# A change to a kernel

A Trainium2 kernel in Tile. Each change is traced through the code before it is run; then its result is given, and at the end why.

## The inputs

From the reference program:

~~~python
kernel_name = 'mk_gnn_ffn_d2_gnn_r16_4c6610'
~~~

The reference program's inputs, by name, type and shape:

~~~text
x: float32 [3125, 256]
src: int32 [103125]
dst: int32 [103125]
L0_gnn_W1: float32 [256, 256]
L0_gnn_al1: float32 [256]
L0_gnn_ar1: float32 [256]
L0_gnn_b1: float32 [256]
L0_gnn_W2: float32 [256, 256]
L0_gnn_al2: float32 [256]
L0_gnn_ar2: float32 [256]
L0_gnn_b2: float32 [256]
L0_gnn_W3: float32 [256, 256]
L0_gnn_al3: float32 [256]
L0_gnn_ar3: float32 [256]
L0_gnn_b3: float32 [256]
L0_ffn_gate_w: float32 [256, 16]
L0_ffn_gate_b: float32 [16]
L0_ffn_w1: float32 [16, 256, 512]
L0_ffn_w2: float32 [16, 256, 512]
L0_ffn_w3: float32 [16, 512, 256]
L1_gnn_W: float32 [256, 256]
L1_gnn_M: float32 [256, 256]
L1_ffn_W1: float32 [256, 1024]
L1_ffn_b1: float32 [1024]
L1_ffn_Wg: float32 [1024, 8]
L1_ffn_bg: float32 [8]
L1_ffn_Wd: float32 [8, 1024, 256]
L1_ffn_bd: float32 [8, 256]
~~~

## The kernel

This version passes the check below. Parts that the changes do not touch are left out, as marked.

~~~python
from contextlib import ExitStack
import math
import concourse.bass as bass
import concourse.tile as tile
from concourse import mybir
from concourse.bass import ds
from concourse.masks import make_identity
from concourse._compat import with_exitstack
F32 = mybir.dt.float32
F16 = mybir.dt.float16
BF16 = mybir.dt.bfloat16
I32 = mybir.dt.int32
# ... lines 13 to 15 left out
OP = mybir.AluOpType
AX = mybir.AxisListType
PSUM = bass.MemoryType.PSUM
DRAM = bass.MemoryType.DRAM
P = 128
N = 3125
NT = 25
LAST = N - (NT - 1) * P
NP = NT * P
D = 256
# ... lines 26 to 44 left out
    with tc.tile_pool(name="edges", bufs=1) as ep, \
# ... lines 46 to 50 left out
        key = ep.tile([EP, ET], F32, name="key")
# ... lines 52 to 60 left out
        with tc.tile_pool(name="eps", bufs=2, space=PSUM) as pp:
# ... lines 62 to 117 left out
        with tc.tile_pool(name="oh", bufs=2) as op_, \
             tc.tile_pool(name="ctb", bufs=2) as cp, \
             tc.tile_pool(name="acc", bufs=1, space=PSUM) as ap_, \
# ... lines 121 to 129 left out
                    acc = ap_.tile([P, 4, 512], F32, name="acc")
# ... lines 131 to 176 left out
    with tc.tile_pool(name="ln", bufs=1) as one, tc.tile_pool(name="lnw", bufs=3) as wp, \
# ... lines 178 to 194 left out
    ps = pp.tile([P, D], F32, name="ps_m")
# ... lines 196 to 199 left out
    for j, to in enumerate((el, er)):
# ... lines 201 to 206 left out
    at = wp.tile([P, n, e], F32, name="fm_at")
    nc.vector.tensor_tensor(at, p, m[:, :, None].to_broadcast([P, n, e]), op=OP.is_equal)
    places = iota[:, None, :].to_broadcast([P, n, e])
    nc.vector.tensor_tensor(at, at, places, op=OP.mult)
    i = wp.tile([P, n], F32, name="fm_i")
    nc.vector.tensor_reduce(i, at, AX.X, OP.min)
    hot = wp.tile([P, n, e], F32, name="fm_hot")
# ... lines 214 to 226 left out
    with tc.tile_pool(name="gw", bufs=1) as cp, tc.tile_pool(name="gh", bufs=2) as hp:
# ... lines 228 to 242 left out
        with tc.tile_pool(name="g0", bufs=1) as p0, tc.tile_pool(name="g0w", bufs=2) as wp, \
# ... lines 244 to 250 left out
        with tc.tile_pool(name="gr", bufs=1) as rp, tc.tile_pool(name="gb", bufs=2) as bp, \
# ... lines 252 to 280 left out
                    acc = op_.tile([P, D + 1], F32, name="acc")
# ... lines 282 to 312 left out
    with tc.tile_pool(name="e1", bufs=1) as cp, tc.tile_pool(name="ew", bufs=2) as ep, \
# ... lines 314 to 319 left out
        with tc.tile_pool(name="egw", bufs=2) as wp, tc.tile_pool(name="egp", bufs=1, space=PSUM) as pp:
# ... lines 321 to 338 left out
        with tc.tile_pool(name="ep1", bufs=3, space=PSUM) as pp, \
# ... lines 340 to 368 left out
def sum_layer(tc, x, xnT, ct, w, m):
    nc = tc.nc
    with tc.tile_pool(name="s1", bufs=1) as cp, tc.tile_pool(name="sb", bufs=3) as bp, \
# ... lines 372 to 404 left out
    row = cp.tile([nh, P], F32, name="t_b1r")
    nc.scalar.dma_start(row, b1.rearrange("(k p) -> k p", p=P))
    col = cp.tile([P, nh], F32, name="t_b1")
    with tc.tile_pool(name="tp0", bufs=1, space=PSUM) as pp:
        ps = pp.tile([P, nh], F32, name="ps_b1")
# ... lines 410 to 412 left out
def top1_layer(tc, x, xnT, iota, weights, out):
# ... lines 414 to 416 left out
    with tc.tile_pool(name="th", bufs=2) as hp, tc.tile_pool(name="ts", bufs=2) as wp, \
         tc.tile_pool(name="tph", bufs=2, space=PSUM) as pp, \
         tc.tile_pool(name="tpg", bufs=2, space=PSUM) as pg, \
# ... lines 420 to 455 left out
SUBS = NX0 * (CAP0 - EACH * P) // SHARE
BETWEEN = 5
CAP1 = 1024
SLOTS = (N + NX1 * (P - 1)) // P
# ... lines 460 to 464 left out
def counters(tc, cp):
    nc = tc.nc
    before = cp.tile([P, P], BF16, name="before")
    nc.gpsimd.memset(before, 1.0)
    nc.gpsimd.affine_select(before, before, pattern=[[1, P]], compare_op=OP.is_gt, fill=0.0, base=0,
                            channel_multiplier=-1)
    every = cp.tile([P, P], BF16, name="every")
    nc.gpsimd.memset(every, 1.0)
    return before, every
def table(nc, pool, behind, func):
    one = pool.tile([P, 1], F32, name="table")
    nc.scalar.activation(one, behind[:, 0:1], func, scale=0.0, bias=1.0)
def keep_warm(nc, ps, held, rows, times):
    for _ in range(times):
        nc.tensor.matmul(ps, held, rows, start=True, stop=True)
def independent(tc, group, made):
    tc.declare_no_dep(made.ins, group=group, reason="rows of different tokens")
    tc.add_to_no_dep_group(group, made.ins)
class Router:
    def __init__(self, tc, cp, ident, eps, iota, count, rows, sums, gate_w, gate_b, table):
        nc = self.nc = tc.nc
# ... lines 486 to 491 stand in the diff
        nc.sync.dma_start(self.gb, spread(gate_b, NX0))
        spare = cp.tile([P, D], F32, name="spare")
        nc.gpsimd.memset(spare, 0.0)
        for q in range(0, CAP0, P):
            nc.sync.dma_start(sums[NP + q:NP + q + P], spare)
        self.real = cp.tile([P, NT], F32, name="real")
        nc.gpsimd.memset(self.real, 1.0)
        nc.gpsimd.affine_select(self.real, self.real, pattern=[[-P, NT]], compare_op=OP.is_gt, fill=0.0, base=N,
# ... lines 500 to 502 left out
        self.pre = cp.tile([P, NT + 1, NX0], BF16, name="pre0")
# ... lines 504 to 510 left out
    def group(self, wp, rp, pp, x, t0, n):
        tc, nc = self.tc, self.nc
        tiles = range(t0, t0 + n)
        mv = wp.tile([P, n, 2], F32, name="g_mv")
        rstd = wp.tile([P, 2, n], F32, name="g_rstd")
        own = []
# ... lines 517 to 526 left out
        def gate():
            pz = pp.tile([P, n, NX0], F32, name="ps_z")
            for i, t in enumerate(tiles):
                row = rp.tile([P, ROW0], F32, name="row")
# ... lines 531 to 541 left out
        def send():
# ... lines 543 to 548 left out
            if t0 + n == NT - 1:
                table(nc, wp, m2, AF.Sqrt)
            nc.vector.tensor_scalar(wt[:, 0], m2, 1.0, None, op0=OP.add)
            nc.vector.reciprocal(wt[:, 0], wt[:, 0])
            nc.vector.tensor_tensor(wt[:, 1], m2, wt[:, 0], op=OP.mult)
            sel = wp.tile([P, n, NX0], BF16, name="g_sel")
# ... lines 555 to 565 stand in the diff
            for j, hot in enumerate((hot1, hot2)):
                nc.vector.tensor_tensor(hot, hot, place, op=OP.mult)
                tf = wp.tile([P, n], F32, name="g_tf")
                nc.vector.tensor_reduce(tf, hot, AX.X, OP.add)
                nc.vector.tensor_tensor(to[:, j], tf, self.off[:, t0:t0 + n], op=OP.add)
            for i, t in enumerate(tiles):
                other = rp.tile([P, ROW0], F32, name="row2")
# ... lines 573 to 580 left out
    def finish(self, cp, pp, over):
# ... lines 582 to 589 left out
        own = cp.tile([1, NX0], F32, name="more_own")
# ... lines 591 to 595 left out
        table = self.table
# ... lines 597 to 599 left out
        last = cp.tile([1, SUBS], F32, name="more_last")
        nc.gpsimd.iota(last, pattern=[[0, SUBS // 2], [SHARE, 2]], base=NX0 * NP, channel_multiplier=0,
                       allow_small_or_imprecise_dtypes=True)
# ... lines 603 to 615 left out
def routed_experts(tc, x, room, ident, rows, sums, places, w1, w2, w3, load):
# ... lines 617 to 619 left out
    with tc.tile_pool(name="rw", bufs=3) as ep, tc.tile_pool(name="rx", bufs=2) as xp, \
         tc.tile_pool(name="rs", bufs=2) as sp, tc.tile_pool(name="ry", bufs=3) as yp, \
# ... lines 622 to 637 left out
        def fetch(e, behind):
            a = ep.tile([P, KD, HID0], F32, name="w1")
            b = ep.tile([P, KD, HID0], F32, name="w2")
            o = op_.tile([P, nh, D], F32, name="w3")
            if 0 < e < 3:
                for to in (a, b, o):
                    nc.gpsimd.tensor_copy(to[:, 0, 0:1], behind)
            dma = (nc.sync if 0 < e < 3 else nc.scalar).dma_start
            dma(a, w1[e].rearrange("(k p) h -> p k h", p=P))
            dma(b, w2[e].rearrange("(k p) h -> p k h", p=P))
            dma(o, w3[e].rearrange("(k p) f -> p k f", p=P))
            return a, b, o
# ... lines 650 to 757 left out
def routed_top1(tc, x, xnT, ident, iota, count, weights, rows, out, over):
    nc = tc.nc
    before, every = count
    (a, b1, (g, fold), gb), (d, bd) = weights
    nh = HID1 // P
    with tc.tile_pool(name="u1", bufs=1) as cp:
# ... lines 764 to 769 left out
        real = cp.tile([P, NT], F32, name="real")
        nc.gpsimd.memset(real, 1.0)
        nc.gpsimd.affine_select(real, real, pattern=[[-P, NT]], compare_op=OP.is_gt, fill=0.0, base=N,
                                channel_multiplier=-1)
        off = cp.tile([P, NT], F32, name="off")
        nc.vector.tensor_scalar(off, real, -float(NX1 * NP), float(NX1 * NP), op0=OP.mult, op1=OP.add)
        pre = cp.tile([P, NT + 1, NX1], BF16, name="pre")
        nc.vector.memset(pre[:, 0], 0.0)
        table = cp.tile([1, 2, SLOTS], I32, name="table")
        warm = cp.tile([P, P], F32, name="warm")
        nc.gpsimd.memset(warm, 0.0)
        rest = cp.tile([1, 1], I32, name="rest")
        end = cp.tile([1, 4, 2 * NX1], F32, name="end")
        nc.vector.memset(end, 0.0)
        with tc.tile_pool(name="uh", bufs=2) as hp, tc.tile_pool(name="uw", bufs=2) as wp, \
# ... lines 785 to 813 left out
                sel = wp.tile([P, nt, NX1], BF16, name="sel")
# ... lines 815 to 825 left out
                to = wp.tile([P, nt], I32, name="to")
# ... lines 827 to 833 left out
                    row = rp.tile([P, ROW1], F32, name="row")
# ... lines 835 to 912 left out
        def pools(stack, bufs):
            return [stack.enter_context(tc.tile_pool(name=name, bufs=b, **kw)) for name, b, kw in (
# ... lines 915 to 921 left out
PAIR = 2 * P
GROUPS = [(c, min(PAIR, N - c)) for c in range(0, N, PAIR)]
# ... lines 924 to 926 left out
FINISH = [(0, 20), (2, 16), (4, 4), (5, 16)]
TERMS = 18
EARLIER = 16
# ... lines 930 to 949 stand in the diff
    w, al, ar, b = layers[i]
    we = cp.tile([P, KD, D + 2], F32, name="we")
    at = cp.tile([P, 2, D], F32, name="wa")
    bt = cp.tile([P, D], F32, name="wb")
    if behind is not None:
        for to in (we[:, 0], at[:, 0], at[:, 1], bt):
            nc.gpsimd.tensor_copy(to[:, 0:1], behind)
    nc.sync.dma_start(at[:, 0], spread(al, D))
    nc.sync.dma_start(at[:, 1], spread(ar, D))
    nc.sync.dma_start(we[:, :, :D], w.rearrange("(k p) f -> p k f", p=P))
    def products(behind=None):
        nc.sync.dma_start(bt, spread(b, D))
        junk = one.tile([P, D], F32, name="wjunk")
        if behind is not None:
            nc.vector.tensor_copy(junk[:, 0:1], behind)
        for k in range(KD):
            for j in range(2):
                nc.vector.scalar_tensor_tensor(junk, we[:, k, :D], 1.0, at[:, j], op0=OP.mult, op1=OP.mult,
                                               accum_out=we[:, k, D + j:D + j + 1])
    return we, bt, products
# ... lines 970 to 972 left out
def block(big, d=D):
    return big.tile([P, NT * ROW], F32, name="big")[:, :NT * d].rearrange("p (t d) -> p t d", d=d)
class Sources:
    def __init__(self, tc, big, small):
        self.nc = tc.nc
        self.h = block(big, ROW)
        self.rho = self.h[:, :, D + 1]
        self.lr = small.tile([P, 2, NT], F32, name="lr")
        for to in (self.h[:, NT - 1], self.lr[:, :, NT - 1]):
            self.nc.gpsimd.memset(to, 0.0)
    def put(self, pp, t, r, xTs, w, at=()):
        self.keep(t, r, self.multiply(pp, r, xTs, w, at))
    def multiply(self, pp, r, xTs, w, at=()):
        nc, pss = self.nc, []
        for i, xT in enumerate(xTs):
            ps = at[i] if i < len(at) else pp.tile([P, D + 2], F32, name="ps_m")
            for k in range(KD):
                nc.tensor.matmul(ps[:r], xT[:, k], w[:, k], start=(k == 0), stop=(k == KD - 1))
            pss.append(ps)
        return pss
    def keep(self, t, r, pss):
        nc, n = self.nc, len(pss)
        for i, ps in enumerate(pss):
            nc.vector.tensor_scalar(self.lr[:r, :, t + i], ps[:r, D:], -HELD, HELD, op0=OP.max, op1=OP.min)
        nc.scalar.activation(self.h[:r, t:t + n, D], self.lr[:r, 0, t:t + n], AF.Exp, scale=0.2)
        nc.scalar.activation(self.rho[:r, t:t + n], self.lr[:r, 0, t:t + n], AF.Exp, scale=0.8)
        for i, ps in enumerate(pss):
            nc.scalar.activation(self.h[:r, t + i, :D], ps[:r, :D], AF.Copy, scale=self.h[:r, t + i, D:D + 1])
def dense_attention(tc, dram, counts, x_in, big, ident, eps, layers, src, dst, rows, high, make_router, over, count):
    nc = tc.nc
    with tc.tile_pool(name="dw", bufs=1) as cp, tc.tile_pool(name="dwl", bufs=2) as wl, \
# ... lines 1004 to 1006 left out
        with tc.tile_pool(name="dp", bufs=6) as pmp, tc.tile_pool(name="ds", bufs=2) as sp, \
             tc.tile_pool(name="dpa", bufs=2, space=PSUM) as ap_, \
# ... lines 1009 to 1038 left out
            turned = ap_.tile([P, 2, CHUNK], F32, name="acc")
            made = ap_.tile([P, 2, CHUNK], F32, name="acc")
# ... lines 1041 to 1064 left out
            for a, (c, n) in enumerate(GROUPS):
# ... lines 1066 to 1073 left out
                later = turn(a + 1) if a + 1 < len(GROUPS) else None
# ... lines 1075 to 1078 left out
            def terms(now, a):
                c, n = GROUPS[a]
                ps = pp.tile([P, PAIR], F32, name="ps_m")
                for q in range(0, n, P):
                    nc.tensor.transpose(ps[:, q:q + P], now.lr[:, 1, (c + q) // P:(c + q) // P + 1].to_broadcast([P, P]),
                                        ident)
                tau = sp.tile([P, PAIR], F32, name="tau")
                nc.scalar.activation(tau[:, :n], ps[:, :n], AF.Exp, scale=-0.8)
                return tau
            def onward_steps(at, y, t, r, name, nxt, w, save):
                held = {}
                def turn():
                    ps = pp.tile([P, KD, P], F32, name="ps_m")
                    for k in range(KD):
                        nc.tensor.transpose(ps[:, k, :r], y()[:r, k * P:(k + 1) * P], ident[:r, :r])
                    yT = held["yT"] = sp.tile([P, KD, P], F32, name=name)
                    nc.scalar.activation(yT[:, :, :r], ps[:, :, :r], AF.Relu)
                def multiply():
                    ps, = nxt.multiply(pp, r, [held["yT"][:, :, :r]], w)
                    raw = raws[0].tile([P, D + 2], F32, name="raw", bufs=2)
                    nc.scalar.copy(raw[:r], ps[:r])
                    held["ps"] = [raw]
# ... lines 1101 to 1117 stand in the diff
                    zp = third.enter_context(tc.tile_pool(name="rop", bufs=1, space=PSUM))
# ... lines 1119 to 1147 stand in the diff
                    ahead = list(pairs[a + 1]) if i == 0 and a + 1 < len(GROUPS) else []
                    ready = []
                    tau = tau_next or terms(now, a)
                    acc = ap_.tile([P, 2, CHUNK], F32, name="acc")
                    rest = []
                    if last:
                        for q, t, r in tiles:
                            xi = sp.tile([P, D], F32, name=f"y{q // P}")
                            nc.sync.dma_start(xi[:r], x_in[t * P:t * P + r])
# ... lines 1157 to 1168 stand in the diff
                            locator.find(FIND.index((a, s)) + 1, kp, tau[:, 0:1])
                        later.sort(key=lambda e: e[0])
                        while later and later[0][0] <= s:
                            later.pop(0)[1]()
                        if n <= P // 2:
                            if s % SOME == 0:
                                m = min(SOME, NT - s)
                                few = sp.tile([P, SOME, n], F32, name="few")
                                nc.vector.tensor_tensor(few[:, :m], tau[:, None, :n].to_broadcast([P, m, n]),
                                                        now.rho[:, s:s + m, None].to_broadcast([P, m, n]), op=OP.max)
                                nc.vector.tensor_tensor(few[:, :m], few[:, :m], edges[:, s:s + m, :n], op=OP.mult)
                            at = s % 2 * (P // 2)
# ... lines 1181 to 1190 stand in the diff
                        while ready and ready[0][0] <= s:
# ... lines 1192 to 1202 stand in the diff
                            now_apart.pop(0)[1]()
# ... lines 1204 to 1210 stand in the diff
                            ready.append((s + 2, ahead.pop(0)))
                    def divide(tiles=tiles, acc=acc, rest=rest, b=bt_i, last=last):
                        col = sp.tile([P, 2], F32, name="col")
                        nt, r0 = len(tiles), tiles[0][2]
# ... lines 1215 to 1224 left out
                        for j, (q, t, r) in enumerate(tiles):
                            if last:
                                to, add = y_out[:r, t], rest[j][:r]
                            else:
                                y = sp.tile([P, D], F32, name=f"y{j}")
                                rest.append(y)
                                to, add = y[:r], b[:r]
# ... lines 1232 to 1268 stand in the diff
                what()
            router.finish(wp, zp, over)
            ps = pp.tile([4, P], F32, name="ps_m")
# ... lines 1272 to 1274 left out
            ps = pp.tile([1, 4], F32, name="ps_m")
# ... lines 1276 to 1291 left out
        ps = pp.tile([P, KD, P], F32, name="ps_n")
# ... lines 1293 to 1295 left out
def dense_sum(tc, x, xnT, counts, ws, wm, ident, eps, total):
    nc = tc.nc
    with tc.tile_pool(name="s1", bufs=1) as cp, tc.tile_pool(name="sb", bufs=4) as bp, \
# ... lines 1299 to 1303 left out
        for t0, n in PIECES:
            normalised(nc, yp, tp, x, t0, n, xnT, ident, eps)
            for t in range(t0, t0 + n):
                ps = mp.tile([P, D], F32, name="ps_m")
# ... lines 1308 to 1311 left out
        later = []
# ... lines 1313 to 1316 left out
            acc = po.tile([P, 2, 2, D], F32, name="acc")
# ... lines 1318 to 1338 left out
        row = cp.tile([P, 1], F32, name="seen_row")
# ... lines 1340 to 1342 left out
        ps = mp.tile([1, 1], F32, name="ps_m")
        nc.tensor.matmul(ps, row, ones, start=True, stop=True)
# ... lines 1345 to 1365 left out
    col = cp.tile([P, nh], F32, name="t_b1")
# ... lines 1367 to 1374 left out
WIN = 5
BATCH = 8
HALF = BATCH // 2
TW = 2
# ... lines 1379 to 1381 left out
ER = 25
# ... lines 1383 to 1393 left out
        self.ident = ident
        self.room, self.used = room, 7 * NT * PAIR
        self.low = cp.tile([P, BATCHES, BATCH * TW, 2], F16, name="low")
        self.key = cp.tile([P, BATCHES, BATCH * TW, 2], F16, name="key")
        self.low32 = cp.tile([P, BATCHES, ACT_OH], F32, name="low32")
        for to in (self.low, self.key):
            nc.gpsimd.memset(to[:, BATCHES - 1], 0.0)
        rows = E // (NHEAD * ER)
        whole = self.take(NHEAD * ER, I32)
# ... lines 1403 to 1420 left out
        self.edges = [self.take(2 * RE, I32).rearrange("p (u e) -> p u e", u=2) for _ in range(PARTS)]
        self.work = [self.take(P * TW, F32) for _ in range(3)]
        self.whole = [self.take(P * TW, I32) for _ in range(2)]
        self.less, self.rows = less, rows
        def find(j, pp, behind=None):
# ... lines 1426 to 1457 left out
        at = self.used
        self.used += -(-size // 4) * 4
        return self.room[:, at:at + size].bitcast(dtype)
    def finish(self, j, pp, behind=None):
# ... lines 1462 to 1477 left out
        for of, to in ((low, self.low), (rel, self.key)):
            ps = pp.tile([P, TW, P], F32, name="ps_m")
# ... lines 1480 to 1487 left out
class Counter:
    def __init__(self, tc, cp, op, at, counts):
        nc = self.nc = tc.nc
        self.low, self.low32, self.key, self.op, self.counts = at.low, at.low32, at.key, op, counts
# ... lines 1492 to 1497 left out
        self.made = {}
        end = GROUPS[-1][1]
        nc.gpsimd.memset(counts_of(counts, len(GROUPS) - 1)[:, :, end:end + end % 2], 0.0)
    def make(self, batch, act, behind=None):
        nc, op = self.nc, self.op
        tiles = TW * min(BATCH, N // WIN - batch * BATCH)
# ... lines 1504 to 1513 left out
        for to, iota, of, i in ((ohk, self.iota_k, self.key, 0), (ohs, self.iota_s, self.low, act)):
# ... lines 1515 to 1520 left out
        self.made[batch] = ohs, ohk
# ... lines 1522 to 1533 left out
    def keep(self, acc, d0, m):
        nc, end = self.nc, d0 + m * WIN
        cut = min(end, (d0 // PAIR + 1) * PAIR)
        whole, part = divmod(cut - d0, WIN)
        to = counts_of(self.counts, d0 // PAIR)
# ... lines 1539 to 1543 left out
        if cut < end:
            over = counts_of(self.counts, d0 // PAIR + 1)
            rest = (WIN - part) % WIN
            if rest:
                nc.scalar.copy(over[:, :, :rest], acc[:, whole, :, part:])
            after = m - whole - (1 if rest else 0)
            if after:
                nc.scalar.copy(over[:, :, rest:rest + after * WIN].rearrange("p s (u d) -> p u s d", u=after),
                               acc[:, m - after:m])
# ... lines 1553 to 1567 stand in the diff
        self.hot = at.take(FEW * P, F32).rearrange("p (t j) -> p t j", j=P)
        small = self.small = self.cp.tile([P, 32], F32, name="apart_small")
        one, base, cnt, pair = small[:, 0:1], small[:, 1:2], small[:, 2:8], small[:, 8:18]
        nc.gpsimd.memset(one, 1.0)
        nc.vector.tensor_scalar(rel[w], at.edges[0][w, 0], at.mine[w, 0:1], None, op0=OP.subtract)
        for r in range(WIN + 1):
            nc.vector.scalar_tensor_tensor(junk[w], rel[w], float(r), one[w].to_broadcast([PW, RE]), op0=OP.is_lt,
# ... lines 1575 to 1582 left out
    def rank(self, pp, numbers):
        nc, small = self.nc, self.small
        heavy, upto = (small[:, 18 + j * FEW // 2:18 + (j + 1) * FEW // 2].bitcast(BF16) for j in range(2))
# ... lines 1586 to 1590 left out
        ps = pp.tile([P, FEW], F32, name="ps_m")
        nc.tensor.matmul(ps, self.before, heavy, start=True, stop=False)
        nc.tensor.matmul(ps, self.every, upto, start=False, stop=True)
        yield
        far = small[:, 24:24 + FEW]
        nc.vector.tensor_scalar(far, heavy, -float(2 * P * FEW), float(2 * P * FEW), op0=OP.mult, op1=OP.add)
        nc.vector.tensor_tensor(self.key, ps, far, op=OP.add)
        nc.vector.tensor_scalar(far, ps, float(P - 1), None, op0=OP.is_gt)
        much = self.top[:, 3:4]
        nc.vector.tensor_reduce(much, far, AX.X, OP.max)
        nc.vector.tensor_reduce(far[:, 0:1], self.ends[:, :FEW, 1], AX.X, OP.max)
        nc.vector.scalar_tensor_tensor(much, far[:, 0:1], float(OWN + HEAVY), much, op0=OP.is_gt, op1=OP.max)
# ... lines 1603 to 1610 stand in the diff
        self.numbers = numbers
        self.hots(self.hot)
        rest = small[:, :2 * FEW].rearrange("p (t u) -> p t u", u=2)
        nc.vector.tensor_scalar(rest[:, :, 0], self.ends[:, :FEW, 0], float(OWN), None, op0=OP.add)
        nc.vector.tensor_scalar(rest[:, :, 1], self.ends[:, :FEW, 1], -float(OWN), None, op0=OP.add)
        yield
        ps = pp.tile([P, 2], F32, name="ps_m")
        for t in range(FEW):
            nc.tensor.matmul(ps, self.hot[:, t], rest[:, t], start=(t == 0), stop=(t == FEW - 1))
        yield
# ... lines 1621 to 1710 stand in the diff
    empty0 = cp.tile([P, CAP0 // P, ROW0], F32, name="empty0")
    nc.gpsimd.memset(empty0, 0.0)
    nc.gpsimd.iota(empty0[:, :, D], pattern=[[P, CAP0 // P]], base=SPARE, channel_multiplier=1,
                   allow_small_or_imprecise_dtypes=True)
    empty1 = cp.tile([P, ROW1], F32, name="empty1")
    nc.gpsimd.memset(empty1, 0.0)
    nc.gpsimd.iota(empty1[:, HID1 + D:HID1 + D + 1], pattern=[[0, 1]], base=SPARE, channel_multiplier=1,
                   allow_small_or_imprecise_dtypes=True)
    to = [(rows0[e * NP:e * NP + CAP0].rearrange("(q p) f -> p q f", p=P), empty0) for e in range(NX0)]
    for e in range(NX1):
        for h in (0, CAP1 // 2):
            to.append((rows1[e * NP + h:e * NP + h + CAP1 // 2].rearrange("(q p) f -> p q f", p=P),
                       empty1[:, None, :].to_broadcast([P, CAP1 // 2 // P, ROW1])))
    to.append((rows1[NX1 * NP:], empty1))
    to.append((rows0[NX0 * NP:], empty0[:, 0]))
    return [lambda o=o, i=i: nc.sync.dma_start(o, i) for o, i in to], [empty0[:, 0, 0:1], empty1[:, 0:1]]
@with_exitstack
def routed(ctx: ExitStack, tc: tile.TileContext, i: dict, out: bass.AP, over):
    nc = tc.nc
    const = ctx.enter_context(tc.tile_pool(name="const", bufs=1))
    dram = ctx.enter_context(tc.tile_pool(name="dram", bufs=1, space=DRAM))
# ... lines 1732 to 1734 left out
    rows = dram.tile([NX1 * NP + P, ROW1], F32, name="rows1")
    sums = dram.tile([NP + CAP0, D], F32, name="sums0")
    layers = [[i[f"L0_gnn_{n}{j}"] for n in ("W", "al", "ar", "b")] for j in (1, 2, 3)]
    big = ctx.enter_context(tc.tile_pool(name="big", bufs=2))
    early = ctx.enter_context(tc.tile_pool(name="early", bufs=1))
    more = early.tile([1, 3, SUBS], I32, name="more")
    with tc.tile_pool(name="counts", bufs=1) as kp:
# ... lines 1742 to 1745 left out
        with tc.tile_pool(name="s0", bufs=1) as sp:
# ... lines 1747 to 1828 left out
~~~

## The check

Each version is built for the chip and then run in the instruction-level simulator with its race detector on. The run must end, and the outputs must be finite and agree with the reference within bounds. A version can fail by a data race, a semaphore race, a deadlock, NaN or inf, wrong values, a read of memory that it has not written, or a refusal by the build. The simulator fills memory that was never written with NaN and refuses most reads of bytes that still belong to an earlier tile. Tile gives a tile its slot at its first write; tiles of one tag take their slots in the order in which the code first writes them, while other ready work may be reordered; a deadlock over slots is found when the kernel is built.

## Change 1, to the kernel above

~~~diff
--- before.py
+++ after.py
@@ -486,6 +486,7 @@
         self.table = table
         self.tc, self.ident, self.eps, self.iota, self.rows, self.sums = tc, ident, eps, iota, rows, sums
         self.before, self.every = count
+        self.sent = 0
         self.gw = cp.tile([P, KD, NX0], F32, name="gate_w")
         nc.sync.dma_start(self.gw, gate_w.rearrange("(k p) e -> p k e", p=P))
         self.gb = cp.tile([P, NX0], F32, name="gate_b")
@@ -555,11 +556,13 @@
             both = wp.tile([P, n, NX0], F32, name="g_both")
             nc.vector.tensor_tensor(both, hot1, hot2, op=OP.add)
             nc.vector.tensor_tensor(sel, both, self.real[:, t0:t0 + n, None].to_broadcast([P, n, NX0]), op=OP.mult)
-            for i, t in enumerate(tiles):
-                nc.vector.tensor_tensor(self.pre[:, t + 1], self.pre[:, t], sel[:, i], op=OP.add)
+            k = self.sent
+            self.sent += n
+            for i in range(n):
+                nc.vector.tensor_tensor(self.pre[:, k + i + 1], self.pre[:, k + i], sel[:, i], op=OP.add)
             rank = pp.tile([P, n, NX0], F32, name="ps_z")
             nc.tensor.matmul(rank, self.before, sel, start=True, stop=False)
-            nc.tensor.matmul(rank, self.every, self.pre[:, t0:t0 + n], start=False, stop=True)
+            nc.tensor.matmul(rank, self.every, self.pre[:, k:k + n], start=False, stop=True)
             place = wp.tile([P, n, NX0], F32, name="g_place")
             nc.vector.tensor_tensor(place, rank, self.first[:, None, :].to_broadcast([P, n, NX0]), op=OP.add)
             to = wp.tile([P, 2, n], I32, name="g_to")
@@ -930,20 +933,18 @@
 EARLY = 8
 SOME = 6
 ROW = D + 2
-APART = 2
-FEW = 2 * APART
+SKIP = [0, 2, 1]
+FEW = 4
 OWN = 38
 HEAVY = 20
-SLOTS_OF = [(FEW, HEAVY)] + [(t, OWN) for t in range(FEW)]
 BATCH_OF = 4
-BATCHES_OF = [(t, k, min(BATCH_OF, n - k)) for t, n in SLOTS_OF for k in range(0, n, BATCH_OF)]
-RING = 5
-LANDED = 19.0
+RANK = [(5, 0), (5, 4), (5, 6), (5, 9), (5, 14), (5, 17), (6, 8)]
 FETCH = 11
-BEGIN = 0
-RANK = [(5, 0), (5, 4), (5, 6), (5, 9), (5, 14), (5, 17), (6, 8)]
-EVERY = 1.31
-STEP, LAST_STEP = 0.976, 0.25
+RING = [0, 5, 3]
+LANDED = [0.0, 19.0, 22.0]
+EVERY = [0.0, 1.31, 1.9]
+STEP = [0.0, 0.976, 1.0]
+LAST_STEP = 0.25
 HELD = 64.0
 def attention_weights(tc, cp, one, layers, i, behind=None):
     nc = tc.nc
@@ -1101,17 +1102,27 @@
                 def keep():
                     nxt.keep(t, r, held["ps"])
                     if save:
-                        save.save(nxt, t, r)
+                        save(nxt, t, r)
                 return [(at, turn), (at + 1, multiply), (at + 4, keep)]
             third = ExitStack()
             later = []
             tau_next = None
             now_step = [0]
-            raws, soon = [None], []
+            raws, soon, stays = [None], [], []
             fills = []
             for i in range(3):
                 last = i == 2
                 bt_i = bt
+                if last:
+                    nxt, we_n = None, None
+                else:
+                    nxt = Sources(tc, big, small)
+                    we_n, bt, products = attention_weights(tc, wl, cp, layers, i + 1, now.rho[:, NT - 1:])
+                    products()
+                apart_now, now_apart, fixed = SKIP[i] > 0, [], i == 1
+                if apart_now and not stays:
+                    stays.append(tc.tile_pool(name="hk", bufs=1))
+                    apart.stay(third.enter_context(stays[0]), pp)
                 if last:
                     wp = third.enter_context(tc.tile_pool(name="ro", bufs=2))
                     rp = third.enter_context(tc.tile_pool(name="ror", bufs=4))
@@ -1119,29 +1130,38 @@
                     router = make_router(third.enter_context(tc.tile_pool(name="roc", bufs=1)))
                     y_out = block(big)
                     nc.gpsimd.memset(y_out[:, NT - 1], 0.0)
-                    nxt, we_n = None, None
-                else:
-                    nxt = Sources(tc, big, small)
-                    we_n, bt, products = attention_weights(tc, wl, cp, layers, i + 1, now.rho[:, NT - 1:])
-                    products()
-                apart_now, now_apart = i == 1, []
+                hold, hq = ExitStack(), None
                 if apart_now:
-                    hold = ExitStack()
                     hp = hold.enter_context(tc.tile_pool(name="hp", bufs=1))
                     raws[0] = hp
-                    hq = hold.enter_context(tc.tile_pool(name="hq", bufs=1, space=PSUM))
-                    def finished(t, acc, b=bt_i, nxt=nxt, w=we_n):
+                    if fixed:
+                        hq = hold.enter_context(tc.tile_pool(name="hq", bufs=1, space=PSUM))
+                    def finished(t, acc, b=bt_i, nxt=nxt, w=we_n, i=i, hp=hp):
                         col = hp.tile([P, 1], F32, name="apart_col", bufs=2)
-                        nc.vector.tensor_scalar(col, acc[:, D:], 1e-30, None, op0=OP.max)
-                        nc.vector.reciprocal(col, col)
-                        nc.vector.scalar_tensor_tensor(acc[:, :D], acc[:, :D], col, b, op0=OP.mult, op1=OP.add)
-                        soon.extend(onward_steps(now_step[0] + 1, lambda: acc, t, P, "yT1", nxt, w, None))
-                    now_apart += apart.events(finished)
+                        apart.pinned(lambda: nc.vector.tensor_scalar(col, acc[:, D:], 1e-30, None, op0=OP.max))
+                        apart.pinned(lambda: nc.vector.reciprocal(col, col))
+                        to, add = (acc[:, :D], b) if i < 2 else (y_out[:, t], y_out[:, t])
+                        apart.pinned(lambda: nc.vector.scalar_tensor_tensor(to, acc[:, :D], col, add, op0=OP.mult,
+                                                                            op1=OP.add))
+                        if i < 2:
+                            soon.extend(onward_steps(now_step[0] + 1, lambda: acc, t, P, "yT1", nxt, w,
+                                                     lambda *of: apart.save(of[0], i + 1, *of[1:])))
+                        elif t % 2:
+                            steps = router.group(wp, rp, zp, y_out, t - 1, 2)
+                            start = now_step[0] + 1
+                            start += max(0, 15 - start % NT) if start % NT < 18 else NT + 15 - start % NT
+                            soon.extend(zip((start, start + 2, start + 5), steps))
+                    now_apart += apart.events(i, hq, finished)
+                    if last:
+                        for t in range(2 * SKIP[i]):
+                            nc.sync.dma_start(y_out[:, t], x_in[t * P:(t + 1) * P])
+                            nc.gpsimd.tensor_tensor(y_out[:, t], y_out[:, t], bt_i, op=OP.add)
                 order = ExitStack()
-                if apart_now:
+                if fixed:
                     order.enter_context(tc.manual_schedule())
+                apart.last = [] if apart_now and not fixed else None
                 for a, (c, n) in enumerate(GROUPS):
-                    if apart_now and a < APART:
+                    if a < SKIP[i]:
                         continue
                     tiles = [(q, (c + q) // P, min(P, n - q)) for q in range(0, n, P)]
                     edges = counts_of(counts, a)
@@ -1157,12 +1177,12 @@
                             nc.gpsimd.tensor_tensor(xi[:r], xi[:r], bt_i[:r], op=OP.add)
                             rest.append(xi)
                     for s in range(NT):
-                        now_step[0] = (a - APART) * NT + s
-                        if s == (EARLIER if apart_now else TERMS):
+                        now_step[0] = (a - SKIP[i]) * NT + s
+                        if s == (EARLIER if fixed else TERMS):
                             if a + 1 < len(GROUPS):
                                 tau_next = terms(now, a + 1)
                             else:
-                                tau_next = None if last else terms(nxt, 0 if apart_now else APART)
+                                tau_next = None if last else terms(nxt, SKIP[i + 1])
                         if i == 0 and (a, s) in FINISH:
                             locator.finish(FINISH.index((a, s)) + 1, pp)
                         if i == 0 and (a, s) in FIND:
@@ -1181,10 +1201,11 @@
                             nc.tensor.matmul(acc[at:at + n, 0, :D + 1], few[:, s % SOME], now.h[:, s, :D + 1], start=(s < 2),
                                              stop=(s >= NT - 2))
                         else:
-                            of = (s + FEW) % NT if last and a == 0 else s
+                            of = (s + (2 * SKIP[i - 1] if i and a == SKIP[i] else 0)) % NT
                             pm = pmp.tile([P, PAIR], F32, name="pm")
-                            nc.vector.scalar_tensor_tensor(pm[:, :n], tau[:, :n], now.rho[:, of:of + 1],
-                                                           edges[:, of, :n], op0=OP.max, op1=OP.mult)
+                            apart.pinned(lambda: nc.vector.scalar_tensor_tensor(
+                                pm[:, :n], tau[:, :n], now.rho[:, of:of + 1], edges[:, of, :n], op0=OP.max,
+                                op1=OP.mult))
                             for j, (q, t, r) in enumerate(tiles):
                                 nc.tensor.matmul(acc[:r, j, :D + 1], pm[:, q:q + r], now.h[:, of, :D + 1], start=(s == 0),
                                                  stop=(s == NT - 1))
@@ -1192,11 +1213,9 @@
                             counter.add(kp, ready.pop(0)[1])
                         if i == 0 and (a, s) in prepare:
                             prepare[a, s]()
-                        if apart_now and (a, s) == (APART, BEGIN):
-                            apart.begin(hp, hq, pp, now.lr)
-                        if apart_now and (a, s) == (APART, FETCH):
-                            for b in range(RING):
-                                apart.fetch(b)
+                        if apart_now and (a, s) == (SKIP[i], FETCH):
+                            apart.begin(i, hp, pp, now.lr)
+                        soon.sort(key=lambda e: e[0])
                         while soon and soon[0][0] <= now_step[0]:
                             soon.pop(0)[1]()
                         while now_apart and now_apart[0][0] <= now_step[0]:
@@ -1204,7 +1223,7 @@
                         if s == 2 and fills:
                             for e in empties:
                                 nc.gpsimd.tensor_scalar(e, tau[:, 0:1], 0.0, None, op0=OP.mult)
-                        if s % 8 == 2 and fills:
+                        if s % 6 == 2 and fills:
                             fills.pop(0)()
                         if ahead and s % 3 == 0:
                             counter.make(ahead[0], ACT_OH, tau[:, 0:1] if a == 0 and s < 6 else None)
@@ -1232,37 +1251,36 @@
                             nc.vector.scalar_tensor_tensor(to, acc[:r, j, :D], col[:r, j:j + 1], add, op0=OP.mult,
                                                            op1=OP.add)
                     later = [(at - NT, what) for at, what in later]
-                    sooner = 2 if a == len(GROUPS) - 2 else 5 if i == 0 and a == len(GROUPS) - 1 else 0
+                    sooner = 2 if a == len(GROUPS) - 2 else 5 if not last and a == len(GROUPS) - 1 else 0
                     later.append((8 - sooner, divide))
                     if last:
                         norm, gate, send = router.group(wp, rp, zp, y_out, tiles[0][1], len(tiles))
                         later += [(9 - sooner, norm), (11 - sooner, gate), (14 - sooner, send)]
                     for j, (q, t, r) in enumerate(tiles if not last else []):
-                        def onward(j=j, t=t, r=r, rest=rest, nxt=nxt, w=we_n, save=(i == 0)):
+                        def onward(j=j, t=t, r=r, rest=rest, nxt=nxt, w=we_n, i=i):
                             ps = pp.tile([P, KD, P], F32, name="ps_m")
                             for k in range(KD):
                                 nc.tensor.transpose(ps[:, k, :r], rest[j][:r, k * P:(k + 1) * P], ident[:r, :r])
                             yT = sp.tile([P, KD, P], F32, name=f"yT{j}")
                             nc.scalar.activation(yT[:, :, :r], ps[:, :, :r], AF.Relu)
                             nxt.put(pp, t, r, [yT[:, :, :r]], w)
-                            if save:
-                                apart.save(nxt, t, r)
-                        if a < len(GROUPS) - 1 if apart_now else sooner == 5:
+                            apart.save(nxt, i + 1, t, r)
+                        if i == 1 - (a == len(GROUPS) - 1):
                             later += onward_steps(10 + 3 * j - sooner, lambda j=j, rest=rest: rest[j], t, r, f"yT{j}", nxt, we_n,
-                                                  None if apart_now else apart)
+                                                  lambda *of, i=i: apart.save(of[0], i + 1, *of[1:]))
                         else:
-                            later.append((10 + 3 * j, onward))
+                            later.append((10 + 3 * j - sooner, onward))
                     if i == 0 and a == 1:
-                        fills, empties = spare_rows(tc, cp, *rows)
+                        fills, empties = spare_rows(tc, lp, *rows)
                 if i == 0:
                     first.close()
                 for _, what in now_apart:
                     what()
                 for _, what in soon:
                     what()
+                soon.clear()
                 order.close()
-                if apart_now:
-                    hold.close()
+                hold.close()
                 nc.vector.tensor_reduce(top[:, i:i + 1], now.lr, AX.XY, OP.max, apply_absolute_value=True)
                 now = nxt
             for _, what in later:
@@ -1553,15 +1571,25 @@
 class Apart:
     def __init__(self, tc, cp, dram, locator, before, every, ident, top):
         nc = self.nc = tc.nc
+        self.tc = tc
         self.cp, self.dram, self.locator, self.ident, self.top = cp, dram, locator, ident, top
         self.before, self.every = before, every
         self.ends = cp.tile([P, FEW + 1, 2], F32, name="ends")
         self.key = cp.tile([P, FEW], F32, name="heavy_key")
-        self.width = sum(n for _, n in SLOTS_OF)
+        self.width = HEAVY + FEW * OWN
         self.who = cp.tile([P, self.width], I32, name="apart_who")
-        self.table = dram.tile([N, ROW], F32, name="apart_rows")
-    def save(self, sources, t, r):
-        self.nc.sync.dma_start(self.table[t * P:t * P + r], sources.h[:r, t])
+        self.tables = [dram.tile([N, ROW], F32, name=f"apart_rows{i}") if SKIP[i] else None for i in range(3)]
+        self.last = None
+    def pinned(self, what):
+        if self.last is None:
+            return what()
+        with self.tc.issue_after(self.last[0]) if self.last else ExitStack():
+            made = what()
+        self.last[:] = [made.ins]
+        return made
+    def save(self, sources, i, t, r):
+        if SKIP[i]:
+            self.nc.sync.dma_start(self.tables[i][t * P:t * P + r], sources.h[:r, t])
     def bounds(self):
         nc, at, w = self.nc, self.locator, slice(0, PW)
         rel, junk = (at.take(RE, F32) for _ in range(2))
@@ -1603,8 +1631,10 @@
         nc.vector.tensor_scalar(much, much, 2.0 * LIMIT, None, op0=OP.mult)
         yield
         yield from self.collect(pp, numbers)
-    def hots(self, to):
-        for t in range(FEW):
+    def span(self, t):
+        return (0, HEAVY) if t == FEW else (HEAVY + t * OWN, OWN)
+    def hots(self, to, few=FEW):
+        for t in range(few):
             self.nc.vector.tensor_scalar(to[:, t], self.numbers, self.key[:, t:t + 1], None, op0=OP.is_equal)
     def collect(self, pp, numbers):
         nc, small = self.nc, self.small
@@ -1621,90 +1651,100 @@
         nc.vector.tensor_copy(self.ends[:, FEW], ps)
         at = small[:, 8:8 + FEW + 1].bitcast(I32)
         nc.vector.tensor_copy(at, self.ends[:, :, 0])
-        c = 0
-        for t, n in SLOTS_OF:
+        for t in range(FEW + 1):
+            c, n = self.span(t)
             nc.gpsimd.indirect_dma_start(
                 out=self.who[:, c:c + n], out_offset=None, in_=self.locator.padded.rearrange("(e o) -> e o", o=1),
                 in_offset=bass.IndirectOffsetOnAxis(ap=at[:, t:t + 1], axis=0), bounds_check=E, oob_is_err=False)
-            c += n
         yield
         nc.vector.tensor_scalar(self.who, self.who, 0, N - 1, op0=OP.max, op1=OP.min)
-    def begin(self, hp, hq, pp, lr):
+    def stay(self, hk, pp):
         nc = self.nc
-        self.hp, self.hq = hp, hq
-        numbers = hp.tile([P, P], F32, name="numbers")
+        numbers = self.numbers = hk.tile([P, P], F32, name="numbers")
         nc.gpsimd.iota(numbers, pattern=[[1, P]], base=0, channel_multiplier=0, allow_small_or_imprecise_dtypes=True)
-        self.numbers = numbers
-        hot = hp.tile([P, BATCH_OF, ROW], F32, name="apart_row", bufs=RING)
+        self.back = hk.tile([P, FEW, P], F32, name="hotT")
+        self.real = hk.tile([P, self.width], F32, name="apart_real")
+        for t in range(FEW + 1):
+            c, n = self.span(t)
+            nc.vector.tensor_scalar(self.real[:, c:c + n], numbers[:, :n], self.ends[:, t, 1:2], None, op0=OP.is_lt)
+        self.stayed = False
+    def begin(self, i, hp, pp, lr):
+        nc = self.nc
+        self.hp, self.pp, self.i = hp, pp, i
+        few = 2 * SKIP[i]
+        hot = hp.tile([P, BATCH_OF, ROW], F32, name="apart_row", bufs=RING[i])
         hot = hot.rearrange("p j f -> p (j f)")[:, :FEW * P].rearrange("p (t j) -> p t j", j=P)
         self.hots(hot)
-        self.back = hp.tile([P, FEW, P], F32, name="hotT")
-        ps = pp.tile([P, FEW, P], F32, name="ps_m")
-        for t in range(FEW):
-            nc.tensor.transpose(ps[:, t], hot[:, t], self.ident)
-        nc.scalar.copy(self.back, ps)
+        if not self.stayed:
+            ps = pp.tile([P, FEW, P], F32, name="ps_m")
+            for t in range(FEW):
+                nc.tensor.transpose(ps[:, t], hot[:, t], self.ident)
+            nc.scalar.copy(self.back, ps)
+            self.stayed = True
         self.tau = hp.tile([P, FEW + 1], F32, name="apart_tau")
         nc.scalar.activation(self.tau[:, :FEW], lr[:, 1, :FEW], AF.Exp, scale=-0.8)
         ps = pp.tile([P, 1], F32, name="ps_m")
         for t in range(FEW):
             nc.tensor.matmul(ps, hot[:, t], self.tau[:, t:t + 1], start=(t == 0), stop=(t == FEW - 1))
         nc.scalar.copy(self.tau[:, FEW:], ps)
-        self.real = hp.tile([P, self.width], F32, name="apart_real")
-        c = 0
-        for t, n in SLOTS_OF:
-            nc.vector.tensor_scalar(self.real[:, c:c + n], numbers[:, :n], self.ends[:, t, 1:2], None, op0=OP.is_lt)
-            c += n
         self.ring = {}
+        self.batches = [(t, k, min(BATCH_OF, self.span(t)[1] - k)) for t in [FEW] + list(range(few))
+                        for k in range(0, self.span(t)[1], BATCH_OF)]
+        for b in range(RING[i]):
+            self.fetch(b)
     def fetch(self, b):
         nc = self.nc
-        row = self.hp.tile([P, BATCH_OF, ROW], F32, name="apart_row", bufs=RING)
-        q = sum(m for _, _, m in BATCHES_OF[:b])
-        for j in range(BATCHES_OF[b][2]):
+        row = self.hp.tile([P, BATCH_OF, ROW], F32, name="apart_row", bufs=RING[self.i])
+        t, k, m = self.batches[b]
+        q = self.span(t)[0] + k
+        for j in range(m):
             nc.gpsimd.indirect_dma_start(
-                out=row[:, j], out_offset=None, in_=self.table[:, :],
+                out=row[:, j], out_offset=None, in_=self.tables[self.i][:, :],
                 in_offset=bass.IndirectOffsetOnAxis(ap=self.who[:, q + j:q + j + 1], axis=0))
         self.ring[b] = row
-    def events(self, finished):
+    def events(self, i, hq, finished):
         nc, made = self.nc, []
         state = {}
         def at(q):
-            time, whole = LANDED + EVERY * q, STEP * NT * (len(GROUPS) - 1 - APART)
-            return math.ceil(time / STEP if time < whole else whole / STEP + (time - whole) / LAST_STEP)
+            time, whole = LANDED[i] + EVERY[i] * q, STEP[i] * NT * (len(GROUPS) - 1 - SKIP[i])
+            return math.ceil(time / STEP[i] if time < whole else whole / STEP[i] + (time - whole) / LAST_STEP)
         def batch(b, t, q, m):
             row = state["row"] = self.ring.pop(b)
             co = state["co"] = self.hp.tile([P, BATCH_OF], F32, name="apart_co", bufs=2)
-            nc.vector.scalar_tensor_tensor(co[:, :m], row[:, :m, D + 1], self.tau[:, t:t + 1], self.real[:, q:q + m],
-                                           op0=OP.max, op1=OP.mult)
+            self.pinned(lambda: nc.vector.scalar_tensor_tensor(
+                co[:, :m], row[:, :m, D + 1], self.tau[:, t:t + 1], self.real[:, q:q + m], op0=OP.max, op1=OP.mult))
         def slot(j, first):
             row, co = state["row"], state["co"]
             if first:
                 state["acc"] = self.hp.tile([P, D + 1], F32, name="apart_acc", bufs=2)
-                nc.vector.tensor_scalar(state["acc"], row[:, j, :D + 1], co[:, j:j + 1], None, op0=OP.mult)
+                self.pinned(lambda: nc.vector.tensor_scalar(state["acc"], row[:, j, :D + 1], co[:, j:j + 1], None,
+                                                            op0=OP.mult))
             else:
-                nc.vector.scalar_tensor_tensor(state["acc"], row[:, j, :D + 1], co[:, j:j + 1], state["acc"],
-                                               op0=OP.mult, op1=OP.add)
+                self.pinned(lambda: nc.vector.scalar_tensor_tensor(
+                    state["acc"], row[:, j, :D + 1], co[:, j:j + 1], state["acc"], op0=OP.mult, op1=OP.add))
         def expand(t):
-            ps = state["ps"] = self.hq.tile([P, D + 1], F32, name="apart_ps")
+            ps = state["ps"] = hq.tile([P, D + 1], F32, name="apart_ps") if hq else \
+                self.pp.tile([P, D + 1], F32, name="ps_m")
             nc.tensor.matmul(ps, self.back[:, t], state["heavy"], start=True, stop=True)
         def gather(t):
             acc = state["acc"]
-            nc.vector.tensor_tensor(acc, acc, state["ps"], op=OP.add)
+            self.pinned(lambda: nc.vector.tensor_tensor(acc, acc, state["ps"], op=OP.add))
             finished(t, acc)
         q = 0
-        for b, (t, k, m) in enumerate(BATCHES_OF):
-            made.append((at(q + m), lambda b=b, t=t, q=q, m=m: batch(b, t, q, m)))
+        for b, (t, k, m) in enumerate((t, k, min(BATCH_OF, self.span(t)[1] - k)) for t in [FEW] + list(range(2 * SKIP[i]))
+                                      for k in range(0, self.span(t)[1], BATCH_OF)):
+            own, ends = self.span(t)[0] + k, k + m == self.span(t)[1]
+            made.append((at(q + m), lambda b=b, t=t, own=own, m=m: batch(b, t, own, m)))
             for j in range(m):
                 made.append((at(q + m + j), lambda j=j, first=(k + j == 0): slot(j, first)))
-            if b + RING < len(BATCHES_OF):
-                made.append((at(q + m + m - 1), lambda b=b: self.fetch(b + RING)))
+            made.append((at(q + 2 * m - 1), lambda b=b: b + RING[i] < len(self.batches) and self.fetch(b + RING[i])))
             if t < FEW and k == 20:
-                made.append((at(q + m + m - 1), lambda t=t: expand(t)))
+                made.append((at(q + 2 * m - 1), lambda t=t: expand(t)))
             q += m
-            if k + m == dict(SLOTS_OF)[t]:
-                if t == FEW:
-                    made.append((at(q + m - 1), lambda: state.update(heavy=state["acc"])))
-                else:
-                    made.append((at(q + m - 1), lambda t=t: gather(t)))
+            if ends and t == FEW:
+                made.append((at(q + m - 1), lambda: state.update(heavy=state["acc"])))
+            elif ends:
+                made.append((at(q + m - 1), lambda t=t: gather(t)))
         return made
 def spare_rows(tc, cp, rows0, rows1):
     nc = tc.nc
~~~

### Trace

1. Hunks in order.
- `Router.__init__`: adds `self.sent = 0`.
- `send`: `self.pre` and the second rank matmul are indexed by send order instead of tile number.
- Constants: `SKIP = [0, 2, 1]`, with per-layer `RING`, `LANDED`, `EVERY` and `STEP`. `SLOTS_OF` and `BATCHES_OF` go.
- Layer set-up: `nxt` is made earlier, and there is a new SBUF pool `hk` in `third`. Layer 2 gets pool `hp` too; `hq` exists only in layer 1.
- `finished`: gains a layer 2 branch that writes `y_out` and runs a router group.
- Loop: skipped groups, `terms` target, `of` rotation, pinned vector ops, merged `begin` and fetch, fills at `s % 6`, save lambdas, `spare_rows` from `lp`.
- `Apart`: `tables`, `pinned`, `span`, `stay`, `begin`, `fetch`, `events`.

2. Can out-of-order sends break the prefix? A send takes `k = self.sent`, adds n, and writes `pre[:, k+i+1]` from `pre[:, k+i]`. First send: k=0, n=2 reads pre 0 and 1 and writes 1 and 2. Layer 2 sends groups 1..12 (23 tiles) plus tiles 0 and 1, 25 in all. The last has k=24, n=1 and writes index 25 of a 26-wide tile. Each matmul over `pre[:, k:k+n]` sees, for each of its tiles, exactly the tiles sent before it. Ranks stay unique, and the final total sits in index 25 as before. How `finish` reads it is left out, but the value is the same.

3. Does `terms(nxt, SKIP[i + 1])` read unwritten `lr`? At layer 0 it asks for group 2, tiles 4 and 5, written long before. At layer 1 it asks for group 1, tiles 2 and 3, which are themselves apart tiles. In layer 1 the q total is 20+4·38=172. Tile 2's gather is at(135): (19+176.85)/0.976 gives 201. Tile 3's is at(173): time 245.63 exceeds whole=244, so 250+1.63/0.25 gives 257. `finished` queues turn at 258, multiply at 259 and keep at 262. `terms` runs at a=12, s=16, which is step 266. The write precedes the read by four steps.

4. Are the layer 2 source rows all written before use? The first processed group is a=1 with `of=(s+4)%25`, so tiles 0..3 are read at s=21..24 and tile 24 at s=20. Tile 24 comes from layer 1, a=12: `i == 1 - True` is false, so `onward` is appended at 10-5=5, after `divide` at 3. It runs in layer 2 at s=5. Tiles 22 and 23 have keeps at 12 and 15 inside a=12 of layer 1. Program order holds everywhere.

5. Is the DRAM table complete before the gathers? `begin` with its fetches runs at s=11 of the first processed group. For table 1, layer 0's a=12 uses `onward_steps(5, ...)`, so keep and save land at 9. `raws[0]` is already `hp` when its multiply runs at 6. For table 2, tiles 0..3 save by 262 in layer 1, 4..23 through keep, and 24 at s=5. All are before 11. In the lambda, `of[0]` is nxt and `of[1:]` is (t, r), matching `save(sources, i, t, r)`. In `finished` and `onward` the `i` is bound by default arguments. `tables[0]` is None but is touched only under `if SKIP[i]`.

6. Slot layout: `span(4)=(0,20)` and `span(t)=(20+38t,38)`, the same columns as the old running c for `who`; `real` and `fetch` use them too. Layer 2 batches are the tiles [4,0,1], the same list in `begin` and `events`. The first event is at(4)=ceil(29.6)=30, after `begin` at 11. The last gather, at(97), is 206.3, so 207, inside the 300 steps.

7. Ring slots: layer 2 has RING 3. `hot` takes one slot and the fetches take three, so the third waits for `hot`'s readers (the tau matmuls), which are emitted before it. Later, fetch b+3 is emitted after the slots of b, so that row is free. `hot` flattens to 1032 elements, of which 512 are needed.

8. `apart_acc` has two buffers. Heavy holds one until the layer's last expand, and each tile's must be released before the next tile's first slot. In layer 2 t=0's last reader is emitted at 135, and t=1's first batch comes at 140. In layer 1 the transpose follows one step after gather, and the next batch about four steps later. No circular wait.

9. Layer 2's expand now holds a `ps_m` bank from `pp` until gather. t=0: expand at(47)=112, gather at 135. t=1: at(85)=184, then 207. `terms` falls at 18+25j: 118 lies in the first window and 193 in the second, one each. With two banks this closes: the next terms (143, 218) come after gather. With one bank it would deadlock, because gather follows pm of step 125, which needs that tau. The depth of `pp` is left out; this stays an open risk.

10. `pinned`: layer 0 and layer 1 have `last=None` and call through. Layer 2 chains VectorE ops in emission order; every lambda returns one instruction with `.ins`, as `independent` also uses. NoSync edges along emission order cannot invert a data edge. Whether `apart` exists before the first layer 0 pm lies in left-out lines.

11. The apart write of `y_out`: DMA of x rows, GpSimd adds the layer's `bt_i`, then VectorE computes acc·col+y_out in SBUF, in place on an identical pattern. This equals the ordinary path. acc is [P, 257], and its denominator column is last. The slot of `y_out` is that of layer 1's h, whose readers were all emitted.

12. Does the apart router group interleave with a regular one? It is created at 207; start is 208, 208%25=8, so it moves to 215. Norm, gate and send fall at s=15, 17 and 20. The regular ones are at 9, 11 and 14, so the single `ps_z` buffer and the row tags are used in turn. t0+n=2 does not trigger the table load.

13. Pools: `third` opens `hk` in layer 1, then `hp` and `hq` open and close inside it. In layer 2 the router pools come above `hk` and `hp` is last, closed first. Nesting is proper. `numbers`, `hotT` and `real` persist; `ends` is produced in layer 0's ranking. Layer 2 gains about 12.4 KiB of rows, 2 KiB of acc, and 3.2 KiB of `hk`. The total cannot be formed.

14. Fills: popped at s=2, 8, 14, 20 for a=2..12, 44 chances against 33 before. If `lp` closes with layer 0, it is safest that all are popped by then. The count is NX0+2·NX1+2, and NX0 and NX1 are left out. The raised rate fits the shorter life. PSUM in layer 2 keeps `rop` and adds no pool.

15. Weighing: every printed index, order and lifetime closes. The riskiest new access is `terms(nxt, 1)` reading apart tile 3, closed by keep at 262 against 266. The unseen items are `pp` depth, the creation of `apart`, SBUF room, and `lp` with its fill count, beside how `finish` reads the total. A pass is forecast, with a build failure over slots or space as the main alternative.

Verdict before the run: it passes the check (chance of passing: 79 in 100).

### Result

The version passed the check. It also gave the right result on a Trainium2 chip.

## Why change 1 passed

A near version read memory that it had not written, or went out of bounds:

~~~text
RuntimeError: Attempt to read data for sbuf tensor pre0_7529 (id: 1125) accessed memory that's potentially conflicting with
  - apart_row_7113 (line 1694, id: 1049)
~~~

From that version to this one:

~~~diff
--- before.py
+++ after.py
@@ -487,4 +487,5 @@
         self.tc, self.ident, self.eps, self.iota, self.rows, self.sums = tc, ident, eps, iota, rows, sums
         self.before, self.every = count
+        self.sent = 0
         self.gw = cp.tile([P, KD, NX0], F32, name="gate_w")
         nc.sync.dma_start(self.gw, gate_w.rearrange("(k p) e -> p k e", p=P))
@@ -556,9 +557,11 @@
             nc.vector.tensor_tensor(both, hot1, hot2, op=OP.add)
             nc.vector.tensor_tensor(sel, both, self.real[:, t0:t0 + n, None].to_broadcast([P, n, NX0]), op=OP.mult)
-            for i, t in enumerate(tiles):
-                nc.vector.tensor_tensor(self.pre[:, t + 1], self.pre[:, t], sel[:, i], op=OP.add)
+            k = self.sent
+            self.sent += n
+            for i in range(n):
+                nc.vector.tensor_tensor(self.pre[:, k + i + 1], self.pre[:, k + i], sel[:, i], op=OP.add)
             rank = pp.tile([P, n, NX0], F32, name="ps_z")
             nc.tensor.matmul(rank, self.before, sel, start=True, stop=False)
-            nc.tensor.matmul(rank, self.every, self.pre[:, t0:t0 + n], start=False, stop=True)
+            nc.tensor.matmul(rank, self.every, self.pre[:, k:k + n], start=False, stop=True)
             place = wp.tile([P, n, NX0], F32, name="g_place")
             nc.vector.tensor_tensor(place, rank, self.first[:, None, :].to_broadcast([P, n, NX0]), op=OP.add)
~~~

The place most easily broken is the router's running count `self.pre`. Layer 2 now skips group 0 (`SKIP = [0, 2, 1]`), so the first send is for tiles 2 and 3, and tiles 0 and 1 go later.

The near version indexed by tile. Its first send wrote `self.pre[:, 3]` from `self.pre[:, 2]` and multiplied `self.every` by `self.pre[:, 2:4]`. Entry 2 is written only by the send of tile 1, which comes many groups later. So those bytes still belonged to an earlier tile: the message names a read of `pre0` against `apart_row`, the gather ring of the apart work. It does not say which of the two reads came first.

Here `k = self.sent` starts at 0. The first send reads entries 0 and 1 and writes 1 and 2, and each later send starts at the last entry written. With 23 + 2 tiles the last one writes entry 25 of 26. The experts' row positions then follow send order, which stays unique.

The deciding rule is the checker's: it refuses most reads of bytes that still belong to an earlier tile, and both of these reads are among them. The old kernel sent tiles in order in layer 2, so tile index and send index agreed there.

The trace in hindsight. The forecast was right. Step 2 decided it: it ran the send counter from k=0 to k=24, and a recount gives the same. It did not say who writes entry 0, which lies in left-out lines, and step 15 ranked `terms(nxt, 1)` as riskier, though the near run broke at `self.pre`. One figure is off: step 13 puts layer 2's rows at about 12.4 KiB, but three slots of 4 x 258 fp32 values are 12,384 bytes, about 12.1 KiB; the forecast does not rest on it. 

Step 9 left the depth of `pp` open, step 10 the creation of `apart`, step 13 the SBUF total, and step 14 the life of `lp` and the number of fills. The build and the run settle that slots, space and those names suffice; the chip's right result agrees with the values.

To carry over. When a change makes a loop process tiles out of order or skip some, check each running prefix indexed by tile number: its first read must be an entry already written, and it should advance in processing order.
